# A change to a kernel

A Trainium2 kernel in raw Bass for eight cores. Each change is traced through the code before it is run; then its result is given, and at the end why.

## The inputs

From the reference program:

~~~python
kernel_name = 'mk_seq_preln_d1_jaxref_2048_65b3bd'
def setup_inputs(seed: int = 0):
    np.random.seed(seed)
    _w = jnp.asarray
    def _L0_attn_setup():
        import jax, jax.numpy as jnp
        import numpy as np
        BATCH, SEQ, D_MODEL, D_STATE = (4, 4096, 2048, 1024)
        key = jax.random.key(seed)
        kx, kb, kc = jax.random.split(key, 3)
        x = jax.random.normal(kx, (BATCH, SEQ, D_MODEL), dtype=jnp.float32)
        B = jax.random.normal(kb, (D_STATE, D_MODEL), dtype=jnp.float32) * 0.01
        C = jax.random.normal(kc, (D_MODEL, D_STATE), dtype=jnp.float32) * 0.01
        D = jnp.zeros((D_MODEL,), dtype=jnp.float32)
        return {'x': x, 'B': B, 'C': C, 'D': D}
    _L0_attn_in = _L0_attn_setup()
    def _L0_ffn_setup():
        import jax, jax.numpy as jnp
        import numpy as np
        DIM = 2048
        HID = 5632
        ZERO_POINT = 128.0
        def _qlinear(x, wq, scale):
            W = (wq.astype(jnp.float32) - ZERO_POINT) * scale[:, None]
            return jnp.einsum('bsd,hd->bsh', x, W)
        key = jax.random.key(seed)
        ks = jax.random.split(key, 7)
        B, S = (4, 2048)
        sg = jax.random.uniform(ks[1], (HID,)) * (0.02 / np.sqrt(DIM)) + 0.0001
        su = jax.random.uniform(ks[3], (HID,)) * (0.02 / np.sqrt(DIM)) + 0.0001
        sd = jax.random.uniform(ks[5], (DIM,)) * (0.02 / np.sqrt(HID)) + 0.0001
        return {'x': jax.random.normal(ks[0], (B, S, DIM), dtype=jnp.float32), 'wq_gate': jax.random.randint(ks[2], (HID, DIM), 0, 256, dtype=jnp.int32), 's_gate': sg, 'wq_up': jax.random.randint(ks[4], (HID, DIM), 0, 256, dtype=jnp.int32), 's_up': su, 'wq_down': jax.random.randint(ks[6], (DIM, HID), 0, 256, dtype=jnp.int32), 's_down': sd}
    _L0_ffn_in = _L0_ffn_setup()
    _d = {
        "L0_attn_x": _L0_attn_in["x"],
        "L0_attn_B": _L0_attn_in["B"],
        "L0_attn_C": _L0_attn_in["C"],
        "L0_attn_D": _L0_attn_in["D"],
        "L0_ffn_wq_gate": _L0_ffn_in["wq_gate"],
        "L0_ffn_s_gate": _L0_ffn_in["s_gate"],
        "L0_ffn_wq_up": _L0_ffn_in["wq_up"],
        "L0_ffn_s_up": _L0_ffn_in["s_up"],
        "L0_ffn_wq_down": _L0_ffn_in["wq_down"],
        "L0_ffn_s_down": _L0_ffn_in["s_down"],
    }
    _x0 = _d["L0_attn_x"]
    _d["L0_attn_x"] = jax.random.normal(jax.random.fold_in(jax.random.key(seed), 1), (16, 2048, 2048), dtype=_x0.dtype)
    del _x0
    return _d
~~~

## The kernel

This version passes the check below. Parts that the changes do not touch are left out, as marked.

~~~python
import numpy as np
import concourse.bass as bass
import concourse.mybir as mybir
from concourse.bass_utils import run_bass_kernel_spmd
from contextlib import ExitStack
F32 = mybir.dt.float32
BF16 = mybir.dt.bfloat16
FP16 = mybir.dt.float16
I32 = mybir.dt.int32
AF = mybir.ActivationFunctionType
ALU = mybir.AluOpType
NCORE = 8
TOK = 4096
D = 2048
NST = 1024
HID = 5632
DC = D // 128
NCH = NST // 128
HC = HID // 128
SL = 4
NBLK = TOK // 512
NT = TOK // 128
PT = 1024
NPASS = TOK // PT
GT = PT // 128
NSET = HC
NDT = SL * 11
NX = 10
NRING = 6
NLQ = 4
NXS = 5
NX1 = 8
NTMP = 2
EPS = 1e-5
class Lane:
    def __init__(self, sem):
        self.sem = sem
        self.n = 0
class Stream:
    def __init__(self, sem):
        self.sem = sem
        self.n = 0
        self.ops = []
        self.passed = {}
    def wait(self, *tokens):
        for t in tokens:
            if t is None:
                continue
            if isinstance(t, list):
                self.wait(*t)
                continue
            sem, value = t
            if self.passed.get(sem.name, 0) >= value:
                continue
            self.passed[sem.name] = value
            self.ops.append(lambda e, s=sem, v=value: e.wait_ge(s, v))
    def do(self, fn, *tokens, mark=True):
        self.wait(*tokens)
        if not mark:
            self.ops.append(fn)
            return None
        self.n += 1
        self.ops.append(lambda e, f=fn: f(e).then_inc(self.sem, 1))
        return (self.sem, self.n)
    def dma(self, lane, fn, *tokens):
        self.wait(*tokens)
        lane.n += 16
        self.ops.append(lambda e, f=fn: f(e).then_inc(lane.sem, 16))
        return (lane.sem, lane.n)
    def run(self, engine):
        for op in self.ops:
            op(engine)
def build_nc():
    nc = bass.Bass("TRN2", target_bir_lowering=False)
    xin = nc.dram_tensor("xin", [TOK, D], F32, kind="ExternalInput").ap()
    wgi = nc.dram_tensor("wgi", [HC, 128, D], I32, kind="ExternalInput").ap()
    wui = nc.dram_tensor("wui", [HC, 128, D], I32, kind="ExternalInput").ap()
    wdi = nc.dram_tensor("wdi", [SL * 11, 128, D], I32, kind="ExternalInput").ap()
    bmi = nc.dram_tensor("bmi", [NCH, 128, D], F32, kind="ExternalInput").ap()
    cmi = nc.dram_tensor("cmi", [SL, 2, 128, D], F32, kind="ExternalInput").ap()
    sgc = nc.dram_tensor("sgc", [128, HC], F32, kind="ExternalInput").ap()
    suc = nc.dram_tensor("suc", [128, HC], F32, kind="ExternalInput").ap()
    sdb = nc.dram_tensor("sdb", [SL, 128, 512], F32, kind="ExternalInput").ap()
    dbc = nc.dram_tensor("dbc", [128, D], F32, kind="ExternalInput").ap()
    ident = nc.dram_tensor("ident", [128, 128], FP16, kind="ExternalInput").ap()
    out = nc.dram_tensor("out", [TOK, D], F32, kind="ExternalOutput").ap()
    gu_img = nc.dram_tensor("gu_img", [NSET, 128, 4, 1024], FP16, kind="Internal").ap()
    d_img = nc.dram_tensor("d_img", [SL * 11, 128, D], BF16, kind="Internal").ap()
    ds_img = nc.dram_tensor("ds_img", [2, 7, 128, HC // 2, 512], BF16, kind="Internal").ap()
    ht_img = nc.dram_tensor("ht_img", [2, GT, 128, D], FP16, kind="Internal").ap()
    x1_d = nc.dram_tensor("x1_d", [TOK, D], F32, kind="Internal").ap()
    h2_d = nc.dram_tensor("h2_d", [TOK, D], FP16, kind="Internal").ap()
    with ExitStack() as ctx:
        E = ctx.enter_context
        SGC = E(nc.sbuf_tensor("SGC", [128, HC], F32))
        SUC = E(nc.sbuf_tensor("SUC", [128, HC], F32))
        IDENT = E(nc.sbuf_tensor("IDENT", [128, 128], FP16))
        NEGH = E(nc.sbuf_tensor("NEGH", [128, 1], F32))
        NEGZ = E(nc.sbuf_tensor("NEGZ", [128, 1], F32))
        VART = E(nc.sbuf_tensor("VART", [128, 12], F32))
        RSTDT = E(nc.sbuf_tensor("RSTDT", [128, 12], F32))
        NMRT = E(nc.sbuf_tensor("NMRT", [128, 12], F32))
        NMT = E(nc.sbuf_tensor("NMT", [128, 12], F32))
        BNS = E(nc.sbuf_tensor("BNS", [128, 6, 4, 6], F32))
        BNA = E(nc.sbuf_tensor("BNA", [128, 6, 2], F32))
        with ExitStack() as actx:
            A = actx.enter_context
            WB = A(nc.sbuf_tensor("WB", [128, NCH, DC, 128], BF16))
            WC = A(nc.sbuf_tensor("WC", [128, SL, NCH, 512], BF16))
            SFM = A(nc.sbuf_tensor("SFM", [128, NCH, 512], BF16))
            HTM = [A(nc.sbuf_tensor(f"HTM{i}", [128, D], FP16)) for i in range(4)]
            TD = [A(nc.sbuf_tensor(f"TD{i}", [128, 512], F32)) for i in range(2)]
            DBC = A(nc.sbuf_tensor("DBC", [128, D], F32))
            H2T = [A(nc.sbuf_tensor(f"H2T{i}", [128, D], FP16)) for i in range(2)]
            XT = [None] * NX
            for i in (8, 9, 0, 1, 2, 3, 4, 5, 6, 7):
                XT[i] = A(nc.sbuf_tensor(f"XT{i}", [128, D], F32))
            HFM1 = A(nc.sbuf_tensor("HFM1", [128, DC, 512], FP16))
            TDV = A(nc.sbuf_tensor("TDV", [128, 512], F32))
        with ExitStack() as sctx:
            BST = [sctx.enter_context(nc.sbuf_tensor(f"BSTP{i}", [128, 8 * 1024], F32))
                   for i in range(1)]
            BST = [sctx.enter_context(nc.sbuf_tensor(f"BST{i}", [128, D], F32))
                   for i in range(4)]
        with ExitStack() as rctx:
            RING, SDT = [], []
            for i in range(2):
                RING += [rctx.enter_context(nc.sbuf_tensor(f"RING{i}_{j}", [128, D], BF16))
                         for j in range(3)]
                SDT.append(rctx.enter_context(nc.sbuf_tensor(f"SDT{i}", [128, 512], F32)))
        SETW = [E(nc.sbuf_tensor(f"SETW{i}", [128, 7, 1024], FP16)) for i in range(2)]
        TP = [None] * 8
        def tp_over(i, j):
            with ExitStack() as tctx:
                for k in range(i, j):
                    TP[k] = tctx.enter_context(nc.sbuf_tensor(f"TP{k}", [128, 512], F32))
        tp_over(0, 2)
        LQA = E(nc.sbuf_tensor("LQA", [128, 1024], I32))
        GFM = [E(nc.sbuf_tensor("GFM0", [128, HC // 2, PT], BF16))]
        with ExitStack() as xctx:
            X1S = [xctx.enter_context(nc.sbuf_tensor(f"X1S{i}", [128, 512], F32))
                   for i in range(NX1)]
        with ExitStack() as xctx:
            JW = [xctx.enter_context(nc.sbuf_tensor(f"JW{i}", [128, 4, 512], BF16))
                  for i in range(2)]
            JS = [xctx.enter_context(nc.sbuf_tensor(f"JS{i}", [128, 2, 512], BF16))
                  for i in range(4)]
        with ExitStack() as xctx:
            xctx.enter_context(nc.sbuf_tensor("X1SP", [128, 6 * 512], F32))
            LQD = xctx.enter_context(nc.sbuf_tensor("LQD", [128, 1024], I32))
        E(nc.sbuf_tensor("X1SR", [128, NX1 * 512], F32))
        GFM.append(E(nc.sbuf_tensor("GFM1", [128, HC // 2, PT], BF16)))
        with ExitStack() as xctx:
            JS.append(xctx.enter_context(nc.sbuf_tensor("JS4", [128, 2, 512], BF16)))
        tp_over(6, 8)
        E(nc.sbuf_tensor("TPR", [128, 1024], F32))
        with ExitStack() as xctx:
            GY = xctx.enter_context(nc.sbuf_tensor("GY", [128, HC // 2, 512], BF16))
            xctx.enter_context(nc.sbuf_tensor("GYP", [128, 5 * 1024], BF16))
            GX = xctx.enter_context(nc.sbuf_tensor("GX", [128, HC // 2, 512], BF16))
        with ExitStack() as xctx:
            xctx.enter_context(nc.sbuf_tensor("HNP", [128, 4 * 4096], FP16))
            HN = [xctx.enter_context(nc.sbuf_tensor(f"HN{i}", [128, D], FP16)) for i in range(3)]
            xctx.enter_context(nc.sbuf_tensor("HNQ", [128, D], FP16))
            TMX = [xctx.enter_context(nc.sbuf_tensor(f"TMX{i}", [128, 512], F32))
                   for i in range(4)]
        HS = E(nc.sbuf_tensor("HS", [128, 7, 4, 8, 128], FP16))
        tp_over(2, 6)
        with ExitStack() as xctx:
            xctx.enter_context(nc.sbuf_tensor("HTSP", [128, 1024], F32))
            HTS = xctx.enter_context(nc.sbuf_tensor("HTS", [128, 16, 128], FP16))
        TMP = [TP[6], TP[7]] + TMX
        LQB = [E(nc.sbuf_tensor(f"LQB{i}", [128, 1024], I32)) for i in range(2)]
        LQ = [LQA, LQB[0], LQB[1], LQD]
        SDP = E(nc.sbuf_tensor("SDP", [128, 512], F32))
        PS = E(nc.psum_tensor("PS", [128, 8, 512], F32))
        def lane(name):
            return Lane(E(nc.semaphore(name)))
        SP = Stream(E(nc.semaphore("SP_DONE")))
        ACT = Stream(E(nc.semaphore("ACT_DONE")))
        DVE = Stream(E(nc.semaphore("DVE_DONE")))
        POOL = Stream(E(nc.semaphore("POOL_DONE")))
        PE = Stream(E(nc.semaphore("PE_DONE")))
        L_X = [lane(f"L_X{i}") for i in range(NX)]
        L_BST = [lane(f"L_BST{i}") for i in range(4)]
        L_CON = [lane(f"L_CON{i}") for i in range(4)]
        L_X1W = [lane(f"L_X1W{i}") for i in range(NX)]
        L_H2W = [lane(f"L_H2W{i}") for i in range(2)]
        L_TP = [lane(f"L_TP{i}") for i in range(4)]
        L_TPH = [lane(f"L_TPH{i}") for i in range(GT)]
        L_LQ = [lane(f"L_LQ{i}") for i in range(NLQ)]
        L_RING = [lane(f"L_RING{i}") for i in range(NRING)]
        L_IMG = [lane(f"L_IMG{i}") for i in range(NRING)]
        L_SET = [lane(f"L_SET{i}") for i in range(2)]
        L_SIMG = [lane(f"L_SIMG{i}") for i in range(2)]
        L_X1 = [lane(f"L_X1_{i}") for i in range(NX1)]
        L_OUT = [lane(f"L_OUT{i}") for i in range(NX1)]
        L_SD = [lane(f"L_SD{i}") for i in range(2)]
        L_OUTP = [lane(f"L_OUTP{i}") for i in range(NXS)]
        L_JW = [lane(f"L_JW{i}") for i in range(2)]
        L_HN = [lane(f"L_HN{i}") for i in range(3)]
        L_HTS = lane("L_HTS")
        L_HTI = lane("L_HTI")
        L_HS = [lane(f"L_HS{i}") for i in range(4)]
        L_JS = [lane(f"L_JS{i}") for i in range(7)]
# ... lines 206 to 208 left out
        def next_bank():
            bank_last[0] = (bank_last[0] + 1) % 8
            return bank_last[0]
        x_loaded = {}
        x1_stored = {}
        h2_stored = {}
        ln2_applied = {}
        tp_done = [None] * 4
        ln1_applied = {}
# ... lines 218 to 222 left out
        mm_c_last = {}
        def load_x(gi, queue):
            s = gi % NX
            x_loaded[gi] = queue.dma(
                L_X[s], lambda e: e.dma_start(out=XT[s][:], in_=xin[gi * 128:(gi + 1) * 128, :]),
                x1_stored.get(gi - NX), ln2_applied.get(gi - NX))
        mv_used = {}
        def piece(j, c, s, *tokens):
            return DVE.do(lambda e: e.bn_stats(
                BNS[:, j, c, :], XT[s][:, c * 512:(c + 1) * 512]), *tokens, mv_used.get(j))
        def combine(col, j, *tokens):
            tok = DVE.do(lambda e: e.bn_aggr(BNA[:, j, :], BNS[:, j, :, :]), *tokens)
            DVE.do(lambda e: e.tensor_scalar(
                NMT[:, col:col + 1], BNA[:, j, 0:1], -1.0, None, ALU.mult), tok)
            mv_used[j] = DVE.do(lambda e: e.tensor_scalar(
                VART[:, col:col + 1], BNA[:, j, 1:2], EPS, None, ALU.add), tok)
            return mv_used[j]
        def rsqrt(col, *tokens):
            tok = POOL.do(lambda e: e.tensor_tensor(
                RSTDT[:, col:col + 1], VART[:, col:col + 1], NEGH[:], ALU.pow), negh, *tokens)
            return POOL.do(lambda e: e.tensor_tensor(
                NMRT[:, col:col + 1], NMT[:, col:col + 1], RSTDT[:, col:col + 1], ALU.mult), tok)
        def ln1_stats(gi):
            for c in range(4):
                tok = piece(gi % 2, c, gi % NX, x_loaded[gi])
            ln1_nmr[gi] = rsqrt(gi % 8, combine(gi % 8, gi % 2, tok))
        ln1_nmr = {}
        def ln1_apply(gi):
            t, s, i = gi % 8, gi % NX, gi % 4
            ln1_applied[gi] = ACT.do(lambda e: e.activation(
                HTM[i][:], XT[s][:], AF.Identity, bias=NMRT[:, t:t + 1],
                scale=RSTDT[:, t:t + 1]), ln1_nmr[gi], tp_done[i], dterm_done[gi - 4, 3] if gi > 3 else None)
        def transpose_h1(gi, queue):
            t = gi % 4
            tp_done[t] = queue.dma(
                L_TP[t], lambda e: e.dma_start(
                    out=HFM1[:, :, t * 128:(t + 1) * 128], in_=HTM[t][:], transpose=True),
                ln1_applied[gi], mm_b_last.get(gi // 4 - 1))
# ... lines 261 to 284 left out
        def dterm_steps(quarters):
            mul_tok = {}
            def mul(i):
                gi, c = quarters[i]
                q = slice(c * 512, (c + 1) * 512)
                mul_tok[i] = POOL.do(lambda e: e.tensor_tensor(
                    TD[i % 2][:], HTM[gi % 4][:, q], DBC[:, q], ALU.mult),
                    ln1_applied[gi], dbc_loaded, td[i % 2])
            def add(i):
                gi, c = quarters[i]
                q = slice(c * 512, (c + 1) * 512)
                td[i % 2] = POOL.do(lambda e: e.tensor_tensor(
                    XT[gi % NX][:, q], XT[gi % NX][:, q], TD[i % 2][:], ALU.add), mul_tok[i])
                dterm_done[gi, c] = td[i % 2]
            def step(i):
                if i == 0:
                    mul(0)
                if i + 1 < len(quarters):
                    mul(i + 1)
                add(i)
            return [lambda i=i: step(i) for i in range(len(quarters))]
        tdv = [None]
        def dterm_dve(gi, c):
            q = slice(c * 512, (c + 1) * 512)
            tok = DVE.do(lambda e: e.tensor_tensor(
                TDV[:], HTM[gi % 4][:, q], DBC[:, q], ALU.mult), ln1_applied[gi], dbc_loaded, tdv[0])
            tdv[0] = DVE.do(lambda e: e.tensor_tensor(
                XT[gi % NX][:, q], XT[gi % NX][:, q], TDV[:], ALU.add), tok)
            dterm_done[gi, c] = tdv[0]
        def tanh(b, n, mm):
            bank, mm = mm
            tok = ACT.do(lambda e: e.activation(
                SFM[:, n, :], PS[:, bank, :], AF.Tanh), mm, mm_c_last.get(b - 1))
            bank_free[bank] = tok
            return tok
        def mm_b(b, n):
# ... lines 321 to 324 left out
            else:
                PE.wait(*tp_done)
            for c in range(DC):
                tok = PE.do(lambda e, c=c: e.matmul(
                    PS[:, bank, :], WB[:, n, c, :], HFM1[:, c, :],
                    start=(c == 0), stop=(c == DC - 1)), mark=(c == DC - 1))
            mm_b_last[b] = tok
            return bank, tok
        def mm_c(b, g, s, m, tanhs):
            bank = next_bank()
            PE.wait(bank_free[bank])
            for n in range(NCH):
                PE.wait(tanhs[n], c_cast.get((s, n // 4)))
                tok = PE.do(lambda e, n=n: e.matmul(
                    PS[:, bank, :], SFM[:, n, g * 128:(g + 1) * 128], WC[:, s, n, :],
                    start=(n == 0), stop=(n == NCH - 1)), mark=(n == NCH - 1))
            mm_c_last[b] = tok
            return bank, tok
        def evac_c(b, g, s, m, mm):
            (bank, mm), slot = mm, (4 * b + g) % NX
            tok = DVE.do(lambda e: e.tensor_tensor(
                XT[slot][:, s * 512:(s + 1) * 512], PS[:, bank, :],
                XT[slot][:, s * 512:(s + 1) * 512], ALU.add), mm, dterm_done[4 * b + g, s])
            bank_free[bank] = tok
            if 0 < b < NBLK - 1:
                ln2_piece[b, g] = piece(2 + g, s, slot, tok)
            return tok
        ln2_nmr = {}
        ln2_piece = {}
        tile_ev = {}
        def ln2_stats(b, g):
            if b in (0, NBLK - 1):
                for c in range(4):
                    ln2_piece[b, g] = piece(2 + g, c, (4 * b + g) % NX, tile_ev[g])
            ln2_nmr[b, g] = rsqrt(8 + g, combine(8 + g, 2 + g, ln2_piece[b, g]))
        def ln2_apply(b, g):
            gi, i = 4 * b + g, 8 + g
            ln2_applied[gi] = ACT.do(lambda e: e.activation(
                H2T[g % 2][:], XT[gi % NX][:], AF.Identity, bias=NMRT[:, i:i + 1],
                scale=RSTDT[:, i:i + 1]), ln2_nmr[b, g], h2_stored.get(gi - 2))
            store_h2(b, g)
        def store_x1(b, g, ev):
            gi = 4 * b + g
            x1_stored[gi] = (ACT if gi > 25 else SP).dma(
                L_X1W[gi % NX], lambda e: e.dma_start(
                    out=x1_d[gi * 128:(gi + 1) * 128, :], in_=XT[gi % NX][:]), ev)
        def store_h2(b, g):
            gi = 4 * b + g
            h2_stored[gi] = (ACT if gi > 25 else SP).dma(
                L_H2W[g % 2], lambda e: e.dma_start(
                    out=h2_d[gi * 128:(gi + 1) * 128, :], in_=H2T[g % 2][:]), ln2_applied[gi])
        OPERANDS = {5: (4, 3), 4: (3, 4), 1: (5, 5), 3: (0, 6), 2: (6, 0), 7: (1, 1), 6: (2, 2)}
        ORDER = (5, 4, 1, 3, 2, 7, 6)
        BANK_OF = {5: 0, 4: 1, 1: 2, 3: 0, 2: 1, 7: 2, 6: 0}
        lq_user = [None] * NLQ
        lq_loaded = {}
        buf_free = {0: [], 1: [], "t": [], "g0": [], "g1": []}
        set_img = {}
        tile_img = {}
        prod = {}
        add_tok = {}
        slot_tok = {}
        ring_done = {}
        ring_img = {}
        def lq_buf(i):
            if i >= 4 * NSET:
                return (i - 4 * NSET) % 3
            return i % 4
        def load_lq(i, queue=None):
            if i < 4 * NSET:
                n, k = i // 4, i % 4
                src = (wui if n % 2 else wgi)[2 * (n // 2) + k // 2, :, (k % 2) * 1024:(k % 2 + 1) * 1024]
            else:
                t, k = (i - 4 * NSET) // 2, i % 2
                src = wdi[t, :, k * 1024:(k + 1) * 1024]
            bf = lq_buf(i)
            lq_loaded[i] = (queue or SP).dma(
                L_LQ[bf], lambda e: e.dma_start(out=LQ[bf][:], in_=src), lq_user[bf],
                *buf_free["lq", max(bf, 2)])
        def load_next_lq(i):
            for nxt_i in range(i + 1, 4 * NSET + 2 * NDT):
                if lq_buf(nxt_i) == lq_buf(i):
                    load_lq(nxt_i)
                    return
        def set_piece(n, k, engine):
            bf, i = n % 2, 4 * n + k
            before = {0: [3, "d2"], 1: [7], 2: [6], 3: [4, "d1"]}[k]
            tokens = [lq_loaded[i], set_img.get(n - 2), buf_free[bf]] + [
                prod.get((n - 2, x)) or add_tok.get((n - 2, x)) for x in before]
            dst, src = SETW[bf][:, k, :], LQ[lq_buf(i)][:]
            if engine is ACT:
                slot_tok[n, k] = ACT.do(lambda e: e.activation(
                    dst, src, AF.Identity, bias=NEGZ[:], scale=1.0), negz, *tokens)
            else:
                slot_tok[n, k] = POOL.do(lambda e: e.tensor_scalar(
                    dst, src, -128.0, None, ALU.add), *tokens)
            lq_user[lq_buf(i)] = slot_tok[n, k]
            load_next_lq(i)
        def set_load(p, n):
            q, bf = NSET * p + n, n % 2
            tok = SP.dma(
                L_SET[bf], lambda e: e.dma_start(out=SETW[bf][:, 0:4, :], in_=gu_img[n]),
                set_img[n], prod.get((q - 2, 6)) if n >= 2 else None, *buf_free[bf])
            for k in range(4):
                slot_tok[q, k] = tok
        def set_add(p, n):
            q, bf = NSET * p + n, n % 2
            w = SETW[bf]
            def add(name, o, a, b, op, *tokens):
                add_tok[q, name] = DVE.do(lambda e: e.tensor_tensor(
                    w[:, o, :], w[:, a, :], w[:, b, :], op), *tokens)
                return add_tok[q, name]
            s0, s1, s2, s3 = (slot_tok[q, k] for k in range(4))
            old = [prod.get((q - 2, x)) if n >= 2 else None for x in (5, 1, 2)]
            if p == 0:
                w4 = add("w4", 4, 0, 1, ALU.add, s0, s1, old[0], *buf_free[bf])
                add("w5", 5, 0, 3, ALU.add, s3, old[1])
                w6 = add("w6", 6, 2, 3, ALU.add, s2, old[2])
                d1 = add("d1", 1, 1, 3, ALU.subtract, w4)
                d2 = add("d2", 2, 2, 0, ALU.subtract, w6)
                set_img[n] = POOL.dma(
                    L_SIMG[bf], lambda e: e.dma_start(out=gu_img[n], in_=w[:, 0:4, :]), d1, d2)
            else:
                w5 = add("w5", 5, 0, 3, ALU.add, s0, old[1], *buf_free[bf])
                add("w4", 4, 5, 1, ALU.add, w5, old[0])
                add("w6", 6, 5, 2, ALU.add, old[2])
                add_tok[q, "d1"] = add_tok[q, "d2"] = s0
        NEED = {5: "w4", 1: "w5", 2: "w6", 7: "d1", 6: "d2"}
        hs_ready = {}
        hs_tile = [None] * GT
        def hs_view(g, k=slice(0, 2)):
            th = g // 4
            return HS[:, 2 * th + k.start:2 * th + k.stop, g % 4, :, :]
        def load_h2(tiles, queue, *free):
            for g in tiles:
                for k in range(2):
                    hs_tile[g] = queue.dma(
                        L_TPH[g], lambda e, g=g, k=k: e.dma_start(
                            out=hs_view(g, slice(k, k + 1)).rearrange("p s c m -> p (s c) m"),
                            in_=h2_d[g * 128:(g + 1) * 128, k * 1024:(k + 1) * 1024],
                            transpose=True), h2_stored[g], *free)
        hn_loaded = {}
        hn_read = [None] * 3
        def load_hn(tiles, *free):
            for i, g in enumerate(tiles):
                gi = GT + g
                hn_loaded[g] = ACT.dma(
                    L_HN[i], lambda e, i=i, gi=gi: e.dma_start(
                        out=HN[i][:], in_=h2_d[gi * 128:(gi + 1) * 128, :]),
                    h2_stored[gi], hn_read[i], *free)
        def transpose_hn(tiles):
            n = 0
            for i, g in enumerate(tiles):
                for q in range(4):
                    bank = n % 8
                    n += 1
                    PE.wait(hn_loaded[g], bank_free[bank])
                    for c in range(4):
                        tok = PE.do(lambda e, i=i, c=c, q=q, bank=bank: e.matmul(
                            PS[:, bank, c * 128:(c + 1) * 128],
                            HN[i][:, (4 * q + c) * 128:(4 * q + c + 1) * 128], IDENT[:],
                            start=True, stop=True), mark=(c == 3))
                    dst = HS[:, 2 * (g // 4) + q // 2, g % 4, 4 * (q % 2):4 * (q % 2) + 4, :]
                    hs_tile[g] = bank_free[bank] = ACT.do(
                        lambda e, dst=dst, bank=bank: e.activation(
                            dst.rearrange("p c m -> p (c m)"), PS[:, bank, :], AF.Copy), tok)
                hn_read[i] = tok
        ht_stored = {}
        hts_user = [None]
        def ahead_h2(p, g, *free):
            gi = GT * p + g
            tok = SP.dma(L_HTS, lambda e: e.dma_start(
                out=HTS[:], in_=h2_d[gi * 128:(gi + 1) * 128, :], transpose=True),
                h2_stored[gi], hts_user[0], *free)
            ht_stored[p, g] = hts_user[0] = POOL.dma(L_HTI, lambda e: e.dma_start(
                out=ht_img[p - 2, g], in_=HTS[:].rearrange("p c m -> p (c m)")), tok)
        def load_ht(p, s, *free):
            th, k = s // 2, s % 2
            hs_tile[s] = SP.dma(L_HS[s], lambda e: e.dma_start(
                out=HS[:, s, :, :, :].rearrange("p g c m -> p g (c m)"),
                in_=ht_img[p - 2, 4 * th:4 * th + 4, :, k * 1024:(k + 1) * 1024].rearrange(
                    "g p m -> p g m")),
                *[ht_stored[p, 4 * th + g] for g in range(4)], *free)
            hs_tile[4 + s] = None
        def hs_add(p, step, *free):
            o, a, b, op = ((4, 1, 0, ALU.subtract), (1, 1, 3, ALU.add), (5, 0, 3, ALU.add),
                           (6, 2, 3, ALU.subtract), (2, 0, 2, ALU.add))[step]
            before = {1: [hs_ready.get((p, 4))], 2: [hs_ready.get((p, 6))]}.get(o, [])
            hs_ready[p, o] = DVE.do(lambda e: e.tensor_tensor(
                HS[:, o, :, :, :], HS[:, a, :, :, :], HS[:, b, :, :, :], op),
                *hs_tile, *before, *free)
        def g_view(hc, col):
            return GFM[hc % 2][:, hc // 2, col]
# ... lines 518 to 520 left out
        mm_dn = {}
        def run_set(p, n, between=()):
            q, j, up = NSET * p + n, n // 2, n % 2
            i0, i1 = 2 * j, 2 * j + 1
            base = 3 * (n % 2)
# ... lines 526 to 528 left out
            bk = [PS[:, base + i, :] for i in range(3)]
            h0, h1 = slice(0, 512), slice(512, 1024)
            read = {}
            def product(x):
# ... lines 533 to 539 left out
                PE.wait(add_tok[q, NEED[x]] if x in NEED else slot_tok[q, wa])
                PE.wait(hs_ready.get((p, hb)), *hs_tile)
                for c in range(8):
                    tok = PE.do(lambda e, c=c: e.matmul(
                        bk[b].rearrange("p (g m) -> p g m", g=4),
                        SETW[n % 2][:, wa, c * 128:(c + 1) * 128], HS[:, hb, :, c, :],
                        start=(fresh and c == 0), stop=(c == 7),
                        skip_group_check=not fresh), mark=(c == 7))
                prod[q, x] = tok
            def tt(out, in0, in1, op, *tokens):
                return DVE.do(lambda e: e.tensor_tensor(out[:], in0, in1[:], op), *tokens)
            def leave(hc, half, src, *tokens):
                col = h1 if half else h0
                if not up:
                    silu_tok[hc, half] = ACT.do(lambda e: e.activation(
                        g_view(hc, col), src, AF.Silu, scale=SGC[:, hc:hc + 1]),
                        *tokens, mm_dn.get(p - 1), *buf_free["g0" if hc % 2 == 0 else "g1"])
                    return silu_tok[hc, half]
                gmul_tok[hc, half] = DVE.do(lambda e: e.scalar_tensor_tensor(
                    g_view(hc, col), src, SUC[:, hc:hc + 1], g_view(hc, col),
                    ALU.mult, ALU.mult), *tokens, silu_tok[hc, half], su_loaded)
                return gmul_tok[hc, half]
# ... lines 562 to 596 left out
        def ring_of(k):
            return k % NRING if k < 42 else k - 39
        def get_tile(p, k):
            if k >= NDT:
                return
            r = ring_of(k)
            free = [ring_done.get(r)] + buf_free[r // 3]
            if p == 0:
                i = 4 * NSET + 2 * k
                for h in range(2):
                    bf = lq_buf(i + h)
                    tok = DVE.do(lambda e, h=h, bf=bf: e.tensor_scalar(
                        RING[r][:, h * 1024:(h + 1) * 1024], LQ[bf][:], -128.0, None, ALU.add),
                        lq_loaded[i + h], ring_img.get(r), *free)
                    lq_user[bf] = tok
                    load_next_lq(i + h)
                tile_img[k] = POOL.dma(
                    L_IMG[r], lambda e: e.dma_start(out=d_img[k], in_=RING[r][:]), tok)
                ring_img[r] = tile_img[k]
            else:
                tok = SP.dma(
                    L_RING[r], lambda e: e.dma_start(out=RING[r][:], in_=d_img[k]),
                    tile_img[k], *free)
            w_ready[k] = tok
# ... lines 621 to 624 left out
        ROUNDS = (range(0, 3), range(3, 6), range(6, 8))
        def load_x1(slot, gi, s, *free):
            x1_ready[slot] = ACT.dma(
                L_X1[slot], lambda e: e.dma_start(
                    out=X1S[slot][:], in_=x1_d[gi * 128:(gi + 1) * 128, s * 512:(s + 1) * 512]),
                x1_stored[gi], x1_out.get(slot), *free)
        def store_out(queue, slot, gi, s, tok):
            x1_out[slot] = queue.dma(
                (L_OUTP if queue is POOL else L_OUT)[slot], lambda e: e.dma_start(
                    out=out[gi * 128:(gi + 1) * 128, s * 512:(s + 1) * 512], in_=X1S[slot][:]), tok)
        def load_sd(i, dst, s, *free):
            return ACT.dma(L_SD[i], lambda e: e.dma_start(out=dst[:], in_=sdb[s]), *free)
        js_tok = {}
        js_read = [None, None]
        SUMS = {1: (0, 0, 1, 1, ALU.add), 3: (1, 0, 1, 1, ALU.subtract),
                4: (0, 1, 0, 0, ALU.subtract), 6: (0, 0, 1, 0, ALU.add), 7: (0, 1, 1, 1, ALU.add)}
        def job_load(u, *free):
            for i in range(2):
                k = (2 * (u // 11) + i) * 11 + u % 11
                js_read[i] = SP.dma(
                    L_JW[i], lambda e, i=i, k=k: e.dma_start(
                        out=JW[i][:].rearrange("p c m -> p (c m)"), in_=d_img[k]),
                    tile_img[k], *free, *[js_tok.get((u - 1, x)) for x in range(1, 8)])
        def job_sum(u):
            jj, j = u // 11, u % 11
            def half(i, odd):
                return JW[i][:, odd::2, :]
# ... lines 652 to 660 left out
        PRODUCTS = [(0, x) for x in (3, 4, 5, 2, 1, 6, 7)] + [(1, x) for x in (7, 1, 4, 5, 2, 3, 6)]
        GSUM = {5: (0, 0, 1, 0, ALU.add), 2: (0, 1, 1, 1, ALU.add), 1: (0, 0, 1, 1, ALU.add),
                6: (0, 1, 0, 0, ALU.subtract), 7: (1, 0, 1, 1, ALU.subtract)}
        GSUM_AT = {0: (2, 3), 3: (4,), 4: (5,), 5: (6,), 6: (8,), 8: (10,), 9: (11,), 11: (13,)}
        GSUM_FREE = {4: 2, 5: 3, 6: 4, 8: 5, 10: 7, 11: 8, 13: 10}
        GSUM_IN = {2: 0, 3: 1, 4: 0, 5: 1, 6: 0, 7: 0, 8: 1, 10: 0, 11: 1, 13: 0}
        HS_AT = {(9, 1): 3, (11, 1): 0, (11, 3): 1, (12, 1): 2}
        def down_products(p):
# ... lines 669 to 680 left out
            SD = {0: SDP, 1: X1S[5]}
# ... lines 682 to 684 left out
            for i, cell in ((2, "12"), (3, "21"), (5, "22"), (6, "11"), (10, "11"), (11, "21"), (12, "12"), (13, "22")):
                for g in range(4):
                    outs.append((GT * p + 4 * (cell[0] == "2") + g, 2 * (i > 7) + (cell[1] == "2")))
            def x1_ahead(n, *free):
                if n < len(outs):
                    load_x1(n % NXS, *outs[n], *free)
            w_got = set()
            def get(t):
                if t >= len(tiles) or t in w_got:
                    return
                w_got.add(t)
                i, c0 = tiles[t]
                jj, x = PRODUCTS[i]
                nc_ = min(4, 22 - c0)
                r = t % NRING
                w_ready[t] = SP.dma(
                    L_RING[r], lambda e: e.dma_start(
                        out=RING[r][:, 0:nc_ * 512].rearrange("p (c m) -> p c m", c=nc_),
                        in_=ds_img[jj, x - 1, :, c0:c0 + nc_, :]),
                    ring_at.get(t - NRING), *buf_free[r // 3],
                    *[js_tok[11 * jj + j, x] for j in range(c0 // 2, (c0 + nc_) // 2)])
            def gsum(i):
                x = PRODUCTS[i][1]
                dst = (GX, GY)[GSUM_IN[i]]
                a, ta, b, tb, op = GSUM[x]
                free = done[GSUM_FREE[i]] if i > 3 else last
                for h in range(2):
                    cs = slice(11 * h, 11 * h + 11)
                    gsum_tok[i, h] = DVE.do(lambda e, cs=cs: e.tensor_tensor(
                        dst[:, cs, :], GFM[a][:, cs, (h0, h1)[ta]], GFM[b][:, cs, (h0, h1)[tb]],
                        op), free, g_done)
            def operand(i, c, g):
                x = PRODUCTS[i][1]
                if x == 3:
                    return GFM[0][:, c, g * 128:(g + 1) * 128], gmul_tok[2 * c, 0]
                if x == 4:
                    return GFM[1][:, c, 512 + g * 128:512 + (g + 1) * 128], gmul_tok[2 * c + 1, 1]
                k = 6 if i == 7 else i
                buf = (GX, GY)[GSUM_IN[i]]
                return buf[:, c, g * 128:(g + 1) * 128], gsum_tok[k, c // 11]
# ... lines 725 to 761 left out
            def dve(out_, in0, in1, op, *tokens):
                return DVE.do(lambda e: e.tensor_tensor(out_, in0, in1, op), *tokens)
# ... lines 764 to 788 left out
            def reads(i, mm):
                out_later = []
                for g in range(4):
# ... lines 792 to 794 left out
                    A, B = TP[a], TP[b]
# ... lines 796 to 872 left out
                def free_tiles():
                    for k in (1, 3):
                        t_user[1, k] = tp_use[k]
                    hts_user[0] = [tp_use[4], tp_use[5]]
# ... lines 877 to 881 left out
        def load_b(n):
            b_loaded[n] = SP.dma(stage_lane[n], lambda e: e.dma_start(out=stage[n][:], in_=bmi[n]))
        def cast_b(n):
            b_cast[n] = DVE.do(lambda e: e.tensor_copy(
                WB[:, n, :, :], stage[n][:].rearrange("p (c m) -> p c m", c=DC)), b_loaded[n])
        c_loaded = {}
        def load_c(i):
            s, h, stg = i // 2, i % 2, 6 + i % 4
            c_loaded[i] = SP.dma(
                L_X[stg], lambda e: e.dma_start(out=XT[stg][:], in_=cmi[s, h]),
                b_cast[4 + i] if i < 4 else c_cast[(i - 4) // 2, (i - 4) % 2])
        def cast_c(i):
            s, h, stg = i // 2, i % 2, 6 + i % 4
            if i < 4:
                c_cast[s, h] = DVE.do(lambda e: e.tensor_copy(
                    WC[:, s, 4 * h:4 * h + 4, :],
                    XT[stg][:].rearrange("p (n m) -> p n m", n=4)), c_loaded[i], b_cast[3])
            else:
                c_cast[s, h] = ACT.do(lambda e: e.activation(
                    WC[:, s, 4 * h:4 * h + 4, :].rearrange("p n m -> p (n m)"), XT[stg][:],
                    AF.Copy), c_loaded[i], b_cast[3])
# ... lines 903 to 926 left out
        load_x(4, SP)
        ACT.dma(L_CON[1], lambda e: e.dma_start(out=SGC[:], in_=sgc))
        ACT.dma(L_CON[2], lambda e: e.dma_start(out=SUC[:], in_=suc))
        sg_loaded = (L_CON[1].sem, 16)
        su_loaded = (L_CON[2].sem, 16)
        dsteps = []
        HS_AFTER = {7: 0, 9: 2, 11: 1, 13: 3, 15: 4}
# ... lines 934 to 958 left out
        def dterm(n):
            for _ in range(min(n, len(dsteps))):
                dsteps.pop(0)()
        for b in range(NBLK):
# ... lines 963 to 966 left out
            tanhs = [None] * NCH
            if more and b > 0:
                if b == 1:
                    for g in range(4):
                        ln2_stats(0, g)
                for t in range(4 if b > 1 else 2):
                    ln1_stats(nxt[t])
            for n in range(NCH):
                if b > 1:
                    if n == (4 if b == 2 else 1):
                        ln2_apply(b - 1, 3)
                    if b == NBLK - 2 and n == 3:
                        load_h2(range(4), SP, *[x1_stored[gi] for gi in (22, 23)],
                                *[ln2_applied[gi] for gi in (22, 23)])
                    if more and n in (2, 4, 6):
                        ln1_apply(nxt[n // 2 - 1])
                        dsteps += dterm_steps([(nxt[n // 2 - 1], c) for c in range(4)])
                        dterm(4 if n < 6 else 0)
                elif b == 1:
                    if n in (1, 2, 4, 5):
# ... lines 987 to 996 left out
                tanhs[n] = tanh(b, n, mm_b(b, n))
                if b == 1 and n == 5:
                    ln1_stats(10)
                    ln1_stats(11)
# ... lines 1001 to 1017 left out
            else:
                buf_free["lq", 2] = buf_free[0] = buf_free[1] = [mm_b_last[b]]
                buf_free["lq", 3] = [dterm_done[NT - 2, 3], dterm_done[NT - 2, 2]]
                for i in range(4):
                    load_lq(i, ACT)
            order = [(g, s) for s in range(SL) for g in range(4)] if b == 0 else \
                    [(g, s) for g in range(4) for s in range(SL)]
            for m, (g, s) in enumerate(order):
                mm = mm_c(b, g, s, m, tanhs)
                ev = tile_ev[g] = evac_c(b, g, s, m, mm)
                if 0 < b < NBLK - 1 and s == 2 and g > 0:
                    ln2_apply(b, g - 1)
                if b == 0:
# ... lines 1031 to 1035 left out
                dterm(1)
                if more and b > 0 and m in (3, 6, 9, 12):
                    dterm_dve(nxt[3], m // 3 - 1)
                if b > 0 and m in (9, 13):
                    for gi in ahead[m // 4:m // 4 + 1]:
                        load_x(gi, SP)
                if b == NBLK - 2 and m == 11:
                    load_h2(range(4, 8), SP, *[x1_stored[gi] for gi in (24, 25)],
                            *[ln2_applied[gi] for gi in (24, 25)])
                if not more and m in HS_AFTER:
                    hs_add(0, HS_AFTER[m], x1_stored[26], x1_stored[27],
                           ln2_applied[26], ln2_applied[27], mm_b_last[b])
                if not more and m in (4, 13):
                    for k in range(4):
                        set_piece(m // 13, k, ACT if k < 2 else POOL)
                if not more and m == 10:
                    set_add(0, 0)
            if b == 0:
# ... lines 1054 to 1060 left out
        last_dterm = [dterm_done[NT - 2, 3], dterm_done[NT - 2, 2], dterm_done[NT - 1, 3]]
        buf_free["t"] = [last_dterm, *tp_done]
        buf_free["g0"] = [mm_c_last[b], last_dterm, tp_done[0], sg_loaded]
        buf_free["g1"] = [last_dterm]
        sd_last = {0: None, 1: None}
        late = []
        for p in range(NPASS):
            for n in range(NSET):
                if 1 < n + 1 < NSET:
                    if p == 0:
                        set_piece(n + 1, 2, POOL)
                        set_piece(n + 1, 3, POOL)
                    else:
                        set_load(p, n + 1)
                run_set(p, n, late if n == 0 else ())
                if p == 0 and n < 8:
                    if n % 2 == 0:
                        ln2_stats(b, n // 2)
                    else:
                        ln2_apply(b, n // 2)
                if p == 0 and n == 7:
                    buf_free["g1"] = [last_dterm, h2_stored[NT - 1], h2_stored[NT - 2]] + [
                        x1_stored[gi] for gi in range(NT - 4, NT)] + [ln2_applied[NT - 1]]
                if 0 < p < NPASS - 1 and n % 5 == 4:
                    ahead_h2(p + 1, n // 5)
                if p == 1:
                    if n % 2 == 0:
                        job_load(n // 2, *(x1_first if n == 0 else []))
                    else:
                        job_sum(n // 2)
            buf_free["t"] = []
            buf_free["g0"] = buf_free["g1"] = []
            for bf in range(2):
                q = NSET * p + NSET - 2 + bf
                buf_free[bf] = [prod[q, 6]] + ([set_img[NSET - 2 + bf]] if p == 0 else [])
            ring_done.clear()
            if p > 0:
                x1_first = [js_tok[21, x] for x in range(1, 8)] if p == 1 else []
                tp_first = [*t_user.values(), hts_user[0]]
                late = down_products(p)
                continue
            for i in range(NX1):
                load_x1(i, i, 0, list(t_user.values()), lq_user[3])
            sd_tok = load_sd(0, SDP, 0)
            for k in range(5):
                get_tile(p, k)
            last = prod[NSET * p + NSET - 1, 6]
            load_hn(ROUNDS[0], last)
            leaving = []
            tmp_user = [None] * 6
            for k in range(NDT):
                s, j = k // 11, k % 11
                order = range(GT)
                if j == 0 and s > 0:
                    transpose_hn(ROUNDS[s - 1])
                    if s < 3:
                        order = (4, 5, 6, 7, 0, 1, 2, 3)
                    for g, t in leaving:
                        store_out(ACT, g, g, s - 1, t)
                    leaving.clear()
                    for i in range(GT):
                        load_x1(i, i, s)
                    if s < 3:
                        load_hn(ROUNDS[s])
                for g in order:
# ... lines 1126 to 1128 left out
                    for x in range(4):
                        hc = 4 * j + x
                        PE.wait(gmul_tok[hc, g // 4])
                        tok = PE.do(lambda e, g=g, x=x, hc=hc, k=k: e.matmul(
                            PS[:, g, :], g_view(hc, slice(g * 128, (g + 1) * 128)),
                            RING[ring_of(k)][:, x * 512:(x + 1) * 512],
                            start=(hc == 0), stop=(hc == HC - 1)), mark=(x == 3))
                    if j == 10:
                        t = g % (6 if s < 3 else 2)
                        bank_free[g] = DVE.do(lambda e, g=g, t=t: e.tensor_tensor(
                            TMP[t][:], PS[:, g, :], SDP[:], ALU.mult),
                            tok, sd_tok, tmp_user[t], ln2_applied[NT - 1], x1_stored[NT - 1], last)
                        tmp_user[t] = POOL.do(lambda e, g=g, t=t: e.tensor_tensor(
                            X1S[g][:], TMP[t][:], X1S[g][:], ALU.add),
# ... lines 1143 to 1145 left out
                        else:
                            store_out(ACT, g, g, s, tmp_user[t])
                ring_done[ring_of(k)] = tok
                mm_dn[p] = tok
                if k + 5 < 42:
                    get_tile(p, k + 5)
                elif k in (39, 40):
                    get_tile(p, k + 3)
                if j == 10:
                    sd_last[0] = bank_free[GT - 1]
                    if s + 1 < SL:
                        sd_tok = load_sd(0, SDP, s + 1, sd_last[0])
                if 34 <= k < 39:
                    hs_add(p + 1, k - 34, *tmp_user)
                if k == 41:
                    buf_free[0] = [ring_done[r] for r in range(3)] + [
                        ring_img.get(r) for r in range(3)]
                    set_load(p + 1, 0)
# ... lines 1164 to 1173 left out
        def _(sync):
            SP.run(sync)
        @block.scalar
        def _(scalar):
            ACT.run(scalar)
        @block.vector
        def _(vector):
            DVE.run(vector)
        @block.gpsimd
        def _(gpsimd):
            POOL.run(gpsimd)
        @block.tensor
        def _(tensor):
            PE.run(tensor)
        return nc
def kernel(L0_attn_x, L0_attn_B, L0_attn_C, L0_attn_D,
# ... lines 1190 to 1192 left out
    B = np.ascontiguousarray(np.asarray(L0_attn_B, dtype=np.float32))
    C = np.ascontiguousarray(np.asarray(L0_attn_C, dtype=np.float32))
# ... lines 1195 to 1225 left out
~~~

## The check

Each version is built for the chip and then run in the instruction-level simulator with its race detector on. The run must end, and the outputs must be finite and agree with the reference within bounds. A version can fail by a data race, a semaphore race, a deadlock, NaN or inf, wrong values, a read of memory that it has not written, or a refusal by the build. The simulator fills memory that was never written with NaN and refuses most reads of bytes that still belong to an earlier tile. The race detector takes semaphore waits and drains, with what follows from them, as order. Queue order serves between TensorE's matmuls and transposes, except in the row-tile case below; on another engine it does not order a compute instruction's write after an earlier compute instruction's read, whatever the distance. It also counts as data races, when nothing orders them, two engines on one PSUM bank and 32-partition quadrant, reads included; two matmuls from different row tiles of one tiling mode into one bank and quadrant; and two Pool instructions in which different Q7 cores both read or both write the same 16 partitions, the cores being counted from each operand's start partition. A wait on an engine's compute instruction covers its earlier compute instructions. Most reads of SBUF or PSUM bytes last written under another tensor's name are refused, padding included.

## Change 1, to the kernel above

~~~diff
--- before.py
+++ after.py
@@ -87,7 +87,7 @@
     gu_img = nc.dram_tensor("gu_img", [NSET, 128, 4, 1024], FP16, kind="Internal").ap()
     d_img = nc.dram_tensor("d_img", [SL * 11, 128, D], BF16, kind="Internal").ap()
     ds_img = nc.dram_tensor("ds_img", [2, 7, 128, HC // 2, 512], BF16, kind="Internal").ap()
-    ht_img = nc.dram_tensor("ht_img", [2, GT, 128, D], FP16, kind="Internal").ap()
+    ht_img = nc.dram_tensor("ht_img", [3, GT, 128, D], FP16, kind="Internal").ap()
     x1_d = nc.dram_tensor("x1_d", [TOK, D], F32, kind="Internal").ap()
     h2_d = nc.dram_tensor("h2_d", [TOK, D], FP16, kind="Internal").ap()
     with ExitStack() as ctx:
@@ -117,6 +117,7 @@
                 XT[i] = A(nc.sbuf_tensor(f"XT{i}", [128, D], F32))
             HFM1 = A(nc.sbuf_tensor("HFM1", [128, DC, 512], FP16))
             TDV = A(nc.sbuf_tensor("TDV", [128, 512], F32))
+            HTA = A(nc.sbuf_tensor("HTA", [128, 16, 128], FP16))
         with ExitStack() as sctx:
             BST = [sctx.enter_context(nc.sbuf_tensor(f"BSTP{i}", [128, 8 * 1024], F32))
                    for i in range(1)]
@@ -187,7 +188,7 @@
         L_X1W = [lane(f"L_X1W{i}") for i in range(NX)]
         L_H2W = [lane(f"L_H2W{i}") for i in range(2)]
         L_TP = [lane(f"L_TP{i}") for i in range(4)]
-        L_TPH = [lane(f"L_TPH{i}") for i in range(GT)]
+        L_TPH = [lane(f"L_TPH{i}") for i in range(2)]
         L_LQ = [lane(f"L_LQ{i}") for i in range(NLQ)]
         L_RING = [lane(f"L_RING{i}") for i in range(NRING)]
         L_IMG = [lane(f"L_IMG{i}") for i in range(NRING)]
@@ -452,17 +453,16 @@
         NEED = {5: "w4", 1: "w5", 2: "w6", 7: "d1", 6: "d2"}
         hs_ready = {}
         hs_tile = [None] * GT
-        def hs_view(g, k=slice(0, 2)):
-            th = g // 4
-            return HS[:, 2 * th + k.start:2 * th + k.stop, g % 4, :, :]
-        def load_h2(tiles, queue, *free):
-            for g in tiles:
-                for k in range(2):
-                    hs_tile[g] = queue.dma(
-                        L_TPH[g], lambda e, g=g, k=k: e.dma_start(
-                            out=hs_view(g, slice(k, k + 1)).rearrange("p s c m -> p (s c) m"),
-                            in_=h2_d[g * 128:(g + 1) * 128, k * 1024:(k + 1) * 1024],
-                            transpose=True), h2_stored[g], *free)
+        ht_stored = {}
+        hta_tok = [None]
+        def first_h2(g):
+            if g > 0:
+                ht_stored[0, g - 1] = SP.dma(L_TPH[1], lambda e: e.dma_start(
+                    out=ht_img[2, g - 1], in_=HTA[:].rearrange("p c m -> p (c m)")), hta_tok[0])
+            if g < GT:
+                hta_tok[0] = SP.dma(L_TPH[0], lambda e: e.dma_start(
+                    out=HTA[:], in_=h2_d[g * 128:(g + 1) * 128, :], transpose=True),
+                    h2_stored[g], ht_stored.get((0, g - 1)))
         hn_loaded = {}
         hn_read = [None] * 3
         def load_hn(tiles, *free):
@@ -489,7 +489,6 @@
                         lambda e, dst=dst, bank=bank: e.activation(
                             dst.rearrange("p c m -> p (c m)"), PS[:, bank, :], AF.Copy), tok)
                 hn_read[i] = tok
-        ht_stored = {}
         hts_user = [None]
         def ahead_h2(p, g, *free):
             gi = GT * p + g
@@ -502,7 +501,7 @@
             th, k = s // 2, s % 2
             hs_tile[s] = SP.dma(L_HS[s], lambda e: e.dma_start(
                 out=HS[:, s, :, :, :].rearrange("p g c m -> p g (c m)"),
-                in_=ht_img[p - 2, 4 * th:4 * th + 4, :, k * 1024:(k + 1) * 1024].rearrange(
+                in_=ht_img[p - 2 if p else 2, 4 * th:4 * th + 4, :, k * 1024:(k + 1) * 1024].rearrange(
                     "g p m -> p g m")),
                 *[ht_stored[p, 4 * th + g] for g in range(4)], *free)
             hs_tile[4 + s] = None
@@ -976,8 +975,11 @@
                     if n == (4 if b == 2 else 1):
                         ln2_apply(b - 1, 3)
                     if b == NBLK - 2 and n == 3:
-                        load_h2(range(4), SP, *[x1_stored[gi] for gi in (22, 23)],
-                                *[ln2_applied[gi] for gi in (22, 23)])
+                        first_h2(8)
+                        load_ht(0, 0, x1_stored[22], ln2_applied[22])
+                        load_ht(0, 1, x1_stored[23], ln2_applied[23])
+                    if b < 6 and n == 5:
+                        first_h2(2 * b - 4)
                     if more and n in (2, 4, 6):
                         ln1_apply(nxt[n // 2 - 1])
                         dsteps += dterm_steps([(nxt[n // 2 - 1], c) for c in range(4)])
@@ -1039,9 +1041,11 @@
                 if b > 0 and m in (9, 13):
                     for gi in ahead[m // 4:m // 4 + 1]:
                         load_x(gi, SP)
+                if 1 < b < 6 and m == 8:
+                    first_h2(2 * b - 3)
                 if b == NBLK - 2 and m == 11:
-                    load_h2(range(4, 8), SP, *[x1_stored[gi] for gi in (24, 25)],
-                            *[ln2_applied[gi] for gi in (24, 25)])
+                    load_ht(0, 2, x1_stored[24], ln2_applied[24])
+                    load_ht(0, 3, x1_stored[25], ln2_applied[25])
                 if not more and m in HS_AFTER:
                     hs_add(0, HS_AFTER[m], x1_stored[26], x1_stored[27],
                            ln2_applied[26], ln2_applied[27], mm_b_last[b])
@@ -1072,7 +1076,11 @@
                         set_piece(n + 1, 3, POOL)
                     else:
                         set_load(p, n + 1)
-                run_set(p, n, late if n == 0 else ())
+                if p == 0 and n == NSET - 1:
+                    buf_free[0] = [prod[n - 1, 6], set_img[n - 1]]
+                    late = [lambda: get_tile(0, 0), lambda: get_tile(0, 1)]
+                run_set(p, n, late)
+                late = []
                 if p == 0 and n < 8:
                     if n % 2 == 0:
                         ln2_stats(b, n // 2)
@@ -1093,7 +1101,6 @@
             for bf in range(2):
                 q = NSET * p + NSET - 2 + bf
                 buf_free[bf] = [prod[q, 6]] + ([set_img[NSET - 2 + bf]] if p == 0 else [])
-            ring_done.clear()
             if p > 0:
                 x1_first = [js_tok[21, x] for x in range(1, 8)] if p == 1 else []
                 tp_first = [*t_user.values(), hts_user[0]]
@@ -1102,7 +1109,7 @@
             for i in range(NX1):
                 load_x1(i, i, 0, list(t_user.values()), lq_user[3])
             sd_tok = load_sd(0, SDP, 0)
-            for k in range(5):
+            for k in range(2, 5):
                 get_tile(p, k)
             last = prod[NSET * p + NSET - 1, 6]
             load_hn(ROUNDS[0], last)
~~~

### Trace

1. Hunks in order.
- `ht_img` grows from 2 to 3 leading entries (DRAM).
- New SBUF tensor `HTA` [128, 16, 128] FP16, last in the attention context `actx`, after `TDV`.
- `L_TPH` shrinks from 8 semaphores to 2.
- `hs_view` and `load_h2` go; `first_h2(g)` transposes h2 tile g into `HTA` and stores the previous tile to `ht_img[2, g-1]`. `ht_stored` is created earlier.
- `load_ht` indexes `ht_img[2]` for p = 0.
- In the block loop, `first_h2` and `load_ht(0, 0..3)` replace the two `load_h2` calls.
- In pass 0, n = 43 sets `buf_free[0]` early and passes two `get_tile` calls as `late`; `late` is cleared after each `run_set`.
- `ring_done.clear()` goes; the prefetch loop becomes `range(2, 5)`.

2. Tile walk of `first_h2`. With `1 < b < 6`: b=2 gives g=0 at n=5 and g=1 at m=8; b=3 gives 2 and 3; b=5 gives 6 and 7; b=6, n=3 gives g=8. At g=0 there is no store. At g=1, `ht_stored[0, 0]` is set from `HTA` after `hta_tok[0]`, then the next transpose waits for that store. At g=8 only the store of tile 7 is issued. The `n == 5` line stands under `if b > 1`, so b = 0 and 1 issue nothing. All eight tiles are stored once.

3. Is `HTA` overwritten while being stored, or read before it lands? The store waits on `hta_tok[0]`; the transpose waits on `ht_stored.get((0, g - 1))`. Both are full completion counts: lane 0 rises 16 per transpose and lane 1 rises 16 per store, with one DMA of each lane in flight. The increments cannot mix, which answers the Trainium skill's DMA page warning on two DMAs sharing a semaphore.

4. Sources: tile g needs `h2_stored[g]`. Tiles 0 to 7 belong to blocks 0 and 1. At b=2, n=5 tile 0 is needed, and tile 7 is applied at b=2, n=4, long before g=7. The keys exist by then, apart from block 0's unseen application lines, which the old code needed too.

5. Destination of `load_ht(0, s)`. Relative to the end of the small constants, XT8 starts at 110592, XT9 118784, XT0 126976, XT1 135168, XT2 143360, XT3 151552, XT4 159744, XT5 167936. HS starts at 28672+4096+45056+16384+45056+4096 = 143360, and each operand slot takes 4·8·128·2 = 8192. So s=0 lies on XT2 (tile 22), s=1 on XT3 (23), s=2 on XT4 (24), s=3 on XT5 (25). The calls pass exactly `x1_stored` and `ln2_applied` for 22, 23, 24 and 25. At b=6, m=11, `ln2_applied[25]` was created at g=2, s=2 (m=10). Closed.

6. Contents: `HTS`-style images give, for k, columns k·1024 on, hence chunks 8k to 8k+7, matching `HS[:, s, g, c, :]`. `load_ht` waits for `ht_stored[0, 4*th + g]` for its four tiles; tiles 4 to 7 are stored by b=6, n=3, ahead of the m=11 call. `hs_tile[4 + s] = None` only drops entries no longer needed. `hs_add(0, ...)` takes `*hs_tile`, with its four tokens.

7. Early ring tiles. SETW0 spans 14336 bytes; RING 0 to 2 plus SDT0 take 3·4096 + 2048 = 14336, the same bytes. At n=43 the users of SETW0 are set 42's products and image store. `buf_free[0] = [prod[n - 1, 6], set_img[n - 1]]` names `prod[42, 6]` and `set_img[42]`, the same pair the later line computes for bf=0. Product 6 is last in `ORDER`. `get_tile(0, 0)` and `get_tile(0, 1)` write rings 0 and 1, both within SETW0.

8. LQ for these: i = 176 and 177 use buffers 0 and 1, 178 and 179 use 2 and 0. `load_next_lq(176)` issues 179 before tile 1 asks for it. Items 176 to 178 follow the last set users of buffers 0 to 2, whose pieces are issued before set 43's run, except that the place of pieces 0 and 1 and of `between` in `run_set` is left out. No guess is made there.

9. `ring_done.clear()`: at the end of pass 0's sets the dict is still empty, since in pass 0 it fills only in the down loop printed after it. Later passes' printed down code uses `ring_at`. The removal changes nothing visible. `late` from `down_products(p)` is assigned after the n loop, so the clear at n=0 of the next pass follows its use, and the last one survives.

10. Space, in bytes per partition. Constants: SGC 176, SUC 176, IDENT 256, NEGH 4, NEGZ 4, VART, RSTDT, NMRT, NMT 48 each = 192, BNS 6·4·6·4 = 576, BNA 48; sum 1432.
Attention: WB 32768, WC 32768, SFM 8192, HTM 16384, TD 4096, DBC 8192, H2T 8192, XT 81920, HFM1 16384, TDV 2048; sum 210944. Before the change the peak is 212376, without any padding.
`HTA` adds 16·128·2 = 4096: 215040 + 1432 = 216472.

11. Limit: the Trainium skill's SBUF page gives 224 KiB active less a 16 KiB DMA-descriptor scratch, about 208 KiB = 212992. The old peak leaves 616 bytes; the new one is 3480 bytes over. All attention tensors live together in `actx`, so nothing is released before `HTA` is taken.

12. Could the scratch not be reserved here, leaving 229376? The kernel issues many DMAs from POOL, for example `L_SIMG`, whose descriptor rings occupy that carveout. The FFN layout sums to 143360 + 57344 + 8192 + 2048 = 210944 as well, the same ceiling, and it economises hard: `SD = {0: SDP, 1: X1S[5]}` borrows a 2048-byte tile, and `HTS` lies over `TP[4]` and `TP[5]`. That shape fits a budget of 212992 and sits oddly with 17000 free bytes.

13. Weighing: the new ordering holds on the printed lines, including the riskiest access, `load_ht(0, 0)` over XT2, closed by `x1_stored[22], ln2_applied[22]`. The space overrun comes at allocation of `HTA`, before any schedule exists, and does not depend on timing. The forecast is that the build stops for lack of SBUF; the remaining doubt is the exact limit the allocator applies.

Verdict before the run: the build refuses it (chance of passing: 16 in 100).

### Result

The version was refused by the build.

~~~text
AssertionError: ran out of SBUF while allocating tensor HTA (dt.float16[128, 16, 128]); need 4096B, have 288B (base=229056, top=229344)
  line 1223, in kernel: nc = build_nc()
  line 120, in build_nc: HTA = A(nc.sbuf_tensor("HTA", [128, 16, 128], FP16))
~~~

## Trying a fix

Steps 10 and 11 found this: `HTA` needs 4096B, and base=229056 under top=229344 leaves 288B. The repair must supply no new bytes; `TD0` and `TD1` together are 4096 bytes and lie idle between batches of `dterm_steps`, provided that each tile is stored before the next `mul`.

~~~diff
--- before.py
+++ after.py
@@ -110,4 +110,6 @@
             SFM = A(nc.sbuf_tensor("SFM", [128, NCH, 512], BF16))
             HTM = [A(nc.sbuf_tensor(f"HTM{i}", [128, D], FP16)) for i in range(4)]
+            with ExitStack() as hctx:
+                HTA = hctx.enter_context(nc.sbuf_tensor("HTA", [128, 16, 128], FP16))
             TD = [A(nc.sbuf_tensor(f"TD{i}", [128, 512], F32)) for i in range(2)]
             DBC = A(nc.sbuf_tensor("DBC", [128, D], F32))
@@ -118,5 +120,4 @@
             HFM1 = A(nc.sbuf_tensor("HFM1", [128, DC, 512], FP16))
             TDV = A(nc.sbuf_tensor("TDV", [128, 512], F32))
-            HTA = A(nc.sbuf_tensor("HTA", [128, 16, 128], FP16))
         with ExitStack() as sctx:
             BST = [sctx.enter_context(nc.sbuf_tensor(f"BSTP{i}", [128, 8 * 1024], F32))
@@ -455,13 +456,11 @@
         hs_tile = [None] * GT
         ht_stored = {}
-        hta_tok = [None]
         def first_h2(g):
-            if g > 0:
-                ht_stored[0, g - 1] = SP.dma(L_TPH[1], lambda e: e.dma_start(
-                    out=ht_img[2, g - 1], in_=HTA[:].rearrange("p c m -> p (c m)")), hta_tok[0])
-            if g < GT:
-                hta_tok[0] = SP.dma(L_TPH[0], lambda e: e.dma_start(
-                    out=HTA[:], in_=h2_d[g * 128:(g + 1) * 128, :], transpose=True),
-                    h2_stored[g], ht_stored.get((0, g - 1)))
+            dterm(len(dsteps))
+            tok = SP.dma(L_TPH[0], lambda e: e.dma_start(
+                out=HTA[:], in_=h2_d[g * 128:(g + 1) * 128, :], transpose=True),
+                h2_stored[g], ht_stored.get((0, g - 1)), td[0], td[1])
+            ht_stored[0, g] = td[0] = td[1] = SP.dma(L_TPH[1], lambda e: e.dma_start(
+                out=ht_img[2, g], in_=HTA[:].rearrange("p c m -> p (c m)")), tok)
         hn_loaded = {}
         hn_read = [None] * 3
@@ -976,5 +975,4 @@
                         ln2_apply(b - 1, 3)
                     if b == NBLK - 2 and n == 3:
-                        first_h2(8)
                         load_ht(0, 0, x1_stored[22], ln2_applied[22])
                         load_ht(0, 1, x1_stored[23], ln2_applied[23])
~~~

`HTA` now shares the bytes of `TD`, so the old peak returns. The transpose waits for the last adds, and the next `mul` waits for the store. `dterm(len(dsteps))` completes any batch still open, so no live product is overwritten. All eight images are stored by block 5. The risks are unseen uses of `td`, and the early ring tiles, whose place inside `run_set` is not printed. Both look small. Chance of passing: 82 in 100.

The patched version passed the check.

The run confirms that the build accepts `HTA` over `TD0` and `TD1`, and that the patched version meets the check in the simulator; it was not run on a chip. The patch cures the shortage. It gives up the deferred store: SP now waits for each transpose at once, and the next `mul` waits for the store. That `td` holds two tokens and has no other user was guessed from left-out lines. The queue that `transpose_h1` is given is left out too, so the printed lines do not show whether its transposes and those into `HTA` are issued from one engine; transposes in flight together from two engines' queues can corrupt each other on a chip. The added `dterm(len(dsteps))` was not tested alone.

## Why change 1 failed

The rule is that all tensors held at one time, in a scope and in the scopes around it, must fit together below the allocator's top; the code gives the lifetimes and the message gives the top. Before the change, `TDV` closed `actx` at the base that the message reports, and nothing more was taken while that scope was open.

The base fits the code. The attention tensors take 210944. The constants take 1432, or 1600 if each is rounded up to 32 bytes. A 16384-byte reserve, as the Trainium skill's SBUF page describes for DMA descriptors, brings this to 228928. The last 128 bytes are not explained by printed lines.

With the other tensors of `actx` and the descriptor reserve at their sizes, a 4096-byte `HTA` has to lie over bytes already counted, and the waits must then keep the two uses of those bytes apart. Shrinking or moving another tensor would also make room, so the fix text is too strict where it says that the repair must supply no new bytes.

On a chip. The build refuses this version, so no program exists and nothing reaches a chip.

The trace in hindsight. The forecast was right. Steps 10 and 11 decided it: the attention tensors and the constants are all held when `HTA` is taken.

Step 11 is false in its margins: "leaves 616 bytes" should be 288, and "3480 bytes over" should be 3808. Its sum had no rounding or small extra; the allocator's top is 229344, with the reserve counted inside the base.

Step 12 rested on inference about the reserve. The base bears it out: 229056 − 212376 = 16680, which is 16384 plus 296. The supposed "17000 free bytes" did not exist.

The first run ended at the build, so steps 2 to 9 were not run on this version. Step 8 left a doubt about `run_set` open. The patched version keeps the early `get_tile` calls and passed, so no fault showed there. It replaces the deferred store of steps 2 and 3, so its pass does not test that scheme.

To carry over. When a change adds a buffer to an SBUF scope whose tensors are all live together, sum that scope and the constants in bytes, including the 16 KiB descriptor reserve and per-tensor rounding, before tracing any waits.
